# A change to a kernel

A Trainium2 kernel in raw Bass for eight cores. Each change is traced through the code before it is run; then its result is given, and at the end why.

## The inputs

From the reference program:

~~~python
kernel_name = 'mk_seq_preln_d1_jaxref_1024_325dd4'
def setup_inputs(seed: int = 0):
    np.random.seed(seed)
    _w = jnp.asarray
    def _L0_attn_setup():
        import jax, jax.numpy as jnp
        import numpy as np
        DIM = 1024
        HEADS = 16
        GROUPS = 4
        DIM_HEAD = 64
        INNER = HEADS * DIM_HEAD
        KV_DIM = 2 * DIM_HEAD * GROUPS
        B, N = (4, 2048)
        EPS = 1e-06
        def _layernorm(x, scale, bias, eps=EPS):
            mu = jnp.mean(x, axis=-1, keepdims=True)
            var = jnp.mean(jnp.square(x - mu), axis=-1, keepdims=True)
            return (x - mu) * jax.lax.rsqrt(var + eps) * scale + bias
        key = jax.random.key(seed)
        ks = jax.random.split(key, 10)
        lecun = lambda k, shape: jax.random.normal(k, shape, jnp.float32) * (1.0 / np.sqrt(shape[0]))
        return {'x': jax.random.normal(ks[0], (B, N, DIM), jnp.float32), 'ln_scale': jnp.ones((DIM,), jnp.float32), 'ln_bias': jnp.zeros((DIM,), jnp.float32), 'Wq': lecun(ks[1], (DIM, INNER)), 'Wkv': lecun(ks[2], (DIM, KV_DIM)), 'qn_scale': jnp.ones((DIM_HEAD,), jnp.float32), 'qn_bias': jnp.zeros((DIM_HEAD,), jnp.float32), 'kn_scale': jnp.ones((DIM_HEAD,), jnp.float32), 'kn_bias': jnp.zeros((DIM_HEAD,), jnp.float32), 'Wout': lecun(ks[3], (INNER, DIM))}
    _L0_attn_in = _L0_attn_setup()
    def _L0_ffn_setup():
        import jax, jax.numpy as jnp
        import numpy as np
        EMBED_DIM = 1024
        HIDDEN = 4 * EMBED_DIM
        BATCH, SEQ = (4, 4096)
        EPS = 1e-05
        def _quant_weight(w):
            s = jnp.clip(jnp.mean(jnp.abs(w)), EPS, None)
            wq = jnp.clip(jnp.round(w / s), -1.0, 1.0) * s
            return w + jax.lax.stop_gradient(wq - w)
        def _quant_act(x):
            scale = 127.0 / jnp.clip(jnp.max(jnp.abs(x), axis=-1, keepdims=True), EPS, None)
            xq = jnp.clip(jnp.round(x * scale), -128.0, 127.0) / scale
            return x + jax.lax.stop_gradient(xq - x)
        def _bitlinear(x, w):
            return jnp.einsum('bsi,oi->bso', _quant_act(x), _quant_weight(w))
        key = jax.random.key(seed)
        k1, k2, k3 = jax.random.split(key, 3)
        x = jax.random.normal(k1, (BATCH, SEQ, EMBED_DIM), dtype=jnp.float32)
        w1 = jax.random.normal(k2, (HIDDEN, EMBED_DIM), dtype=jnp.float32) * (1.0 / np.sqrt(EMBED_DIM))
        w2 = jax.random.normal(k3, (EMBED_DIM, HIDDEN), dtype=jnp.float32) * (1.0 / np.sqrt(HIDDEN))
        return {'x': x, 'w1': w1, 'w2': w2}
    _L0_ffn_in = _L0_ffn_setup()
    _d = {
        "L0_attn_x": _L0_attn_in["x"],
        "L0_attn_ln_scale": _L0_attn_in["ln_scale"],
        "L0_attn_ln_bias": _L0_attn_in["ln_bias"],
        "L0_attn_Wq": _L0_attn_in["Wq"],
        "L0_attn_Wkv": _L0_attn_in["Wkv"],
        "L0_attn_qn_scale": _L0_attn_in["qn_scale"],
        "L0_attn_qn_bias": _L0_attn_in["qn_bias"],
        "L0_attn_kn_scale": _L0_attn_in["kn_scale"],
        "L0_attn_kn_bias": _L0_attn_in["kn_bias"],
        "L0_attn_Wout": _L0_attn_in["Wout"],
        "L0_ffn_w1": _L0_ffn_in["w1"],
        "L0_ffn_w2": _L0_ffn_in["w2"],
    }
    _x0 = _d["L0_attn_x"]
    _d["L0_attn_x"] = jax.random.normal(jax.random.fold_in(jax.random.key(seed), 1), (16, 2048, 1024), dtype=_x0.dtype)
    del _x0
    return _d
~~~

## The kernel

This version passes the check below. Parts that the changes do not touch are left out, as marked.

~~~python
import numpy as np
import ml_dtypes
from contextlib import ExitStack
import concourse.bass as bass
import concourse.mybir as mybir
from concourse.bass_utils import run_bass_kernel_spmd
from concourse.alu_op_type import AluOpType as OP
F32 = mybir.dt.float32
BF16 = mybir.dt.bfloat16
F16 = mybir.dt.float16
F8 = mybir.dt.float8e4
AF = mybir.ActivationFunctionType
AX = mybir.AxisListType
NSEQ, N, D, NH, NG, DH, HID = 2, 2048, 1024, 16, 4, 64, 4096
NT = NSEQ * N // 128
NB = NSEQ * N // 512
RND = 1536.0
TABLES = "natural_log_exp_and_others"
SLOTS = {"SG": 6, "SH": 4, "LK": 8, "LX": 4, "LAO": 2, "OUT": 4}
DMA = ("CONST", "SG", "SH", "LK", "LX", "LAO", "AOS", "OUT", "SPL", "LXT", "WRO", "WRQ", "WQS", "WOS")
PE_JOBS = ("XT", "KV", "KT", "Q", "QT", "AT", "WO", "YT", "F1", "HT", "F2", "WS")
class Plan:
    def __init__(self):
        self.order = {e: [] for e in ("pe", "act", "dve", "pool", "sp")}
        self.count = {}
        self.value = {}
        self.bank = {}
        self.due = []
        self.now = 0
    def put(self, engine, kind, *ix):
        name = kind + (str(ix[-1] % SLOTS[kind]) if kind in SLOTS else "")
        self.count[name] = self.count.get(name, 0) + 1
        self.value[(kind, *ix)] = (name, self.count[name] * (16 if kind in DMA else 1))
        self.order[engine].append((kind, *ix))
        if kind in PE_JOBS:
            self.bank[(kind, *ix)] = len(self.bank)
    def at(self, delay, engine, kind, *ix):
        self.due.append((self.now + delay, engine, kind, *ix))
    def flush(self, until=None):
        left = []
        for k, (when, *job) in enumerate(self.due):
            if until is not None and tuple(until) in self.value:
                left = left + self.due[k:]
                break
            if when <= self.now or until is not None:
                self.put(*job)
            else:
                left.append((when, *job))
        self.due = left
    def need(self, *job):
        if job not in self.value:
            self.flush(until=job)
        assert job in self.value, job
def make_plan():
    pl = Plan()
    put, at = pl.put, pl.at
    def x_in(b):
        for T in range(4 * b, 4 * b + 4):
            put("sp", "LK", T)
            put("dve", "BN", T)
        put("act", "RX", b)
    def x_norm(b):
        for T in range(4 * b, 4 * b + 4):
            put("dve", "XN", T)
    def xt(b, j):
        put("pe", "XT", b, j)
        put("act" if b < 4 else "dve", "XTE", b, j)
        if j == 3 and b > 0:
            put("sp", "SPL", b)
    def kv(T):
        put("pe", "KV", T)
        put("act", "KVE", T)
        put("dve", "KSQ", T)
        put("dve", "KRD", T)
        if T % 4 == 3:
            put("act", "RK", T // 4)
            for t in range(T - 3, T + 1):
                put("dve", "KN", t)
    def kt(b):
        put("pe", "KT", b)
        put("dve", "KTE", b)
    def q(T, h):
        if T >= 2:
            pl.need("QN", T - 2)
        put("pe", "Q", T, h)
        put("dve", "QE", T, h)
        if h == 1:
            put("pool", "QSQ", T)
            at(1, "dve", "QRD", T)
            at(1, "act", "RQ", T)
            at(2, "dve", "QN", T)
    def qt(T):
        pl.need("QN", T)
        put("pe", "QT", T)
        put("dve", "QTE", T)
    def lao(T):
        put("sp", "LAO", T)
    def at_(T):
        put("pe", "AT", T)
        put("dve", "ATE", T)
    def wo(T, h):
        pl.need("LX", T)
        if T and h == 0:
            pl.need("YQ", T - 1)
        put("pe", "WO", T, h)
        put("dve", "WOE", T, h)
        if h == 1:
            put("dve", "BN3", T)
            at(1, "act", "R3", T)
            at(1, "dve", "YQ", T)
    def yt(T):
        pl.need("YQ", T)
        put("pe", "YT", T)
        put("dve", "YTE", T)
    def f1(T, n):
        if T and n == 0:
            pl.need("HQ", T - 1)
        put("pe", "F1", T, n)
        put("dve", "F1E", T, n)
        if n == 7:
            at(1, "act", "GEL", T)
            at(2, "dve", "HQ", T)
    def ht(T, j):
        pl.need("HQ", T)
        put("pe", "HT", T, j)
        put("dve", "HTE", T, j)
    def f2(T, h, k):
        if k == 0:
            put("pe", "F2", T, h)
        else:
            pl.order["pe"].append(("F2+", T, h, k))
        if k == 3:
            put("dve", "F2E", T, h)
            if h == 1:
                put("sp", "OUT", T)
                if T + 4 < NT:
                    at(1, "sp", "LX", T + 4)
    def F1(T):
        return [(2.0, f1, T, n) for n in range(8)]
    def F2(T):
        return [(2.0, f2, T, h, k) for h in (0, 1) for k in range(4)]
    def HT(T):
        return [(0.6, ht, T, j) for j in range(4)]
    def Q(T):
        return [(2.0, q, T, h) for h in (0, 1)]
    def WO(T):
        return [(2.0, wo, T, h) for h in (0, 1)]
    def sg_user(i):
        if i < 2:
            return ("dve", "WKC", i)
        if i < 6:
            return ("pool", "WQC", i - 2)
        if i < 10:
            return ("act", "WOC", i - 6)
        if i < 42:
            return ("act" if i % 2 else "dve", "WA" if i % 2 else "WD", (i - 10) // 16, (i - 10) % 16)
        return ("dve", "WT", 0, i - 42)
    def weights(i):
        if i < 58:
            job = sg_user(i)
            if job[1] == "WQC":
                put("dve", "WQM", job[2])
            put(*job)
            if job[1] == "WQC" and job[2] == 3:
                put("sp", "WQS", 0)
            if job[1] == "WOC" and job[2] == 3:
                put("sp", "WOS", 0)
            if i in (25, 41):
                put("pe", "WS", job[2])
                put("dve", "WSE", job[2])
            if i + 6 < 58:
                put("sp", "SG", i + 6)
            if i >= 54:
                put("sp", "SH", i - 54)
        else:
            r = i - 58
            put("dve", "WT", 1, r)
            if r + 4 < 16:
                put("sp", "SH", r + 4)
# ... lines 180 to 200 left out
        for T in range(4 * b, 4 * b + 4):
            kv(T)
        weights(2 + b)
        kt(b)
    for T in range(4):
        for h in (0, 1):
            q(T, h)
        if T > 1:
            qt(T - 2)
        for i in range(3):
            weights(6 + 3 * T + i)
    qt(2)
    qt(3)
    x_in(4)
    stream = 18
    tail = []
    for p in range(NB + 2):
        jobs = []
        if p == 0:
            for b in range(4, 8):
                jobs += [(0.0, x_norm, b)]
                if b < 7:
                    jobs += [(0.0, x_in, b + 1)]
                jobs += [(0.6, xt, b, j) for j in range(4)]
                jobs += [(2.0, kv, T) for T in range(4 * b, 4 * b + 4)]
                jobs += [(0.6, kt, b)]
        A = 4 * (p + 1)
        if p < 2:
            jobs += [(0.0, put, "sp", "LXT", p + 1)]
            jobs += Q(A) + Q(A + 1) + [(0.6, qt, A)] + Q(A + 2) + [(0.6, qt, A + 1)] + Q(A + 3)
            jobs += [(0.6, qt, A + 2), (0.6, qt, A + 3)]
            if p == 1:
                jobs += [(0.0, put, "sp", "WRO", 2), (0.0, lao, 0), (0.0, lao, 1)]
                jobs += [(0.0, put, "sp", "LX", t) for t in range(4)]
        else:
            T = 4 * (p - 2)
            jobs += tail[:4] + [(0.6, at_, T), (0.0, lao, T + 2)] + WO(T) + [(0.6, at_, T + 1), (0.0, lao, T + 3)]
            jobs += [(0.6, yt, T)] + WO(T + 1) + F1(T) + tail[4:] + [(0.6, at_, T + 2)]
            jobs += [(0.6, yt, T + 1)] + WO(T + 2) + F1(T + 1) + HT(T) + F2(T) + [(0.6, at_, T + 3)]
            jobs += [(0.6, yt, T + 2)] + WO(T + 3)
            if p < NB - 1:
                jobs += [(0.0, put, "sp", "WRQ", p), (0.0, put, "sp", "LXT", p + 1)]
            jobs += F1(T + 2) + HT(T + 1) + F2(T + 1) + [(0.6, yt, T + 3)]
            if p < NB - 1:
                jobs += Q(A) + Q(A + 1) + Q(A + 2) + [(0.6, qt, A)] + Q(A + 3) + [(0.6, qt, A + 1)]
                jobs += [(0.0, put, "sp", "WRO", p + 1)]
            jobs += F1(T + 3) + HT(T + 2) + F2(T + 2)
            if p < NB - 1:
                jobs += [(0.6, qt, A + 2), (0.6, qt, A + 3)]
            if p <= NB:
                jobs += [(0.0, lao, T + 4), (0.0, lao, T + 5)]
            jobs += HT(T + 3)
            tail = F2(T + 3)
            if p == NB + 1:
                jobs += tail
        total = sum(j[0] for j in jobs)
        pos, spent, granted = 0, 0.0, 0.0
        bonus = 5.0
        base = (total - (4 * bonus if 1 < p < NB else 0)) / 64
        for k in range(64):
            pl.now += 1
            gelu = any(d[2] == "GEL" and d[0] <= pl.now for d in pl.due)
            pl.flush()
            if p < 2 and k % 2 == 0 and stream < 74:
                weights(stream)
                stream += 1
            granted += base + (bonus if gelu and 1 < p < NB else 0.0)
            mid = (spent + granted) / 2
            last = k == 63
            if p < NB:
                i = 128 * p + 2 * k
                for kt2 in (i, i + 1):
                    put("pe", "S", kt2)
                    put("act", "EXP", kt2)
            while pos < len(jobs) and spent + jobs[pos][0] / 2 < mid:
                cost, fn, *args = jobs[pos]
                fn(*args)
                spent += cost
                pos += 1
            if p < NB or (p == NB and k == 0):
                for kt2 in (128 * p + 2 * k - 2, 128 * p + 2 * k - 1):
                    if kt2 >= 0:
                        put("pe", "PV", kt2)
                        if kt2 % 16 == 15:
                            put("dve", "NRM", kt2 // 16)
                        if kt2 % 128 == 127:
                            put("sp", "AOS", kt2 // 128)
            while pos < len(jobs) and (last or spent + jobs[pos][0] / 2 < granted):
                cost, fn, *args = jobs[pos]
                fn(*args)
                spent += cost
                pos += 1
        assert pos == len(jobs)
    pl.now += 9
    pl.flush()
    return pl
class Queue:
    def __init__(self, q, plan, sems):
        self.q, self.plan, self.sems, self.passed = q, plan, sems, {}
    def wait_ge(self, *job):
        name, value = self.plan.value[job]
        if self.passed.get(name, 0) < value:
            self.q.wait_ge(self.sems[name], value)
            self.passed[name] = value
def build_program(detect_races=True):
# ... lines 306 to 309 left out
    x_in = nc.dram_tensor("x", [NSEQ * N, D], F32, kind="ExternalInput").ap()
    wq_in = nc.dram_tensor("wq", [D, D], F32, kind="ExternalInput").ap()
    wkv_in = nc.dram_tensor("wkv", [D, 512], F32, kind="ExternalInput").ap()
    wout_in = nc.dram_tensor("wout", [D, D], F32, kind="ExternalInput").ap()
    w1t_in = nc.dram_tensor("w1t", [D, HID], F32, kind="ExternalInput").ap()
    w2t_in = nc.dram_tensor("w2t", [HID, D], F32, kind="ExternalInput").ap()
    ln2_in = nc.dram_tensor("ln2", [128, 16], F32, kind="ExternalInput").ap()
    qkn_in = nc.dram_tensor("qkn", [128, 4], F32, kind="ExternalInput").ap()
    qkr_in = nc.dram_tensor("qkr", [128, 256], F32, kind="ExternalInput").ap()
    idb_in = nc.dram_tensor("idb", [128, 128], BF16, kind="ExternalInput").ap()
    idh_in = nc.dram_tensor("idh", [128, 128], F16, kind="ExternalInput").ap()
    ones_in = nc.dram_tensor("ones", [128, 128], F32, kind="ExternalInput").ap()
    y_out = nc.dram_tensor("y", [NSEQ * N, D], F32, kind="ExternalOutput").ap()
    scr_x = nc.dram_tensor("scr_x", [NB, 128, 4096], BF16).ap()
    scr_ao = nc.dram_tensor("scr_ao", [NB, 128, 4096], BF16).ap()
    scr_wq = nc.dram_tensor("scr_wq", [128, 8192], BF16).ap()
    scr_wo = nc.dram_tensor("scr_wo", [128, 8192], BF16).ap()
    def sb(name, width, dt):
        return es.enter_context(nc.sbuf_tensor(name, [128, width], dt))[:]
    W1f = sb("W1", 8 * HID, F8)
    W1 = W1f.rearrange("p (c w) -> p c w", w=HID)
    WOB = W1f.bitcast(BF16)[:, 8192:16384]
    W2f = sb("W2", 32 * D, F8)
    W2 = W2f.rearrange("p (c w) -> p c w", w=D)
    WR = sb("WR", 8192, BF16)
    WRc = WR.rearrange("p (c w) -> p c w", w=D)
    K = sb("K", 2 * 2 * N, BF16).rearrange("p (s g n) -> p s g n", s=2, g=2)
    V = sb("V", 2 * 4 * 16 * 65, BF16).rearrange("p (s g k d) -> p s g k d", s=2, g=4, k=16)
    QB = [sb(f"QB{i}", 4096, BF16) for i in range(2)]
    QBc = [a.rearrange("p (c w) -> p c w", w=512) for a in QB]
    WKV = QBc[1]
    P = sb("P", 4 * 1024, BF16).rearrange("p (k w) -> p k w", w=1024)
    AOf = sb("AO", 4 * 1024, BF16)
    AO = AOf.rearrange("p (t w) -> p t w", w=1024)
    XS = sb("XS", 2 * 1024, F32).rearrange("p (k w) -> p k w", w=1024)
    XSb = XS.rearrange("p k w -> p (k w)").bitcast(BF16)
    AOL = XSb[:, 0:2048].rearrange("p (k w) -> p k w", w=1024)
    AOT = XSb[:, 2048:4096].rearrange("p (k c w) -> p k c w", k=2, c=8)
    XQ = sb("XQ", 1024, F32)
    X2 = sb("X2", 4 * 1024, F32).rearrange("p (k w) -> p k w", w=1024)
    XC = sb("XC", 1024, F32)
    YB = sb("YB", 1024, F32)
    YQ = YB.bitcast(F16)[:, 0:1024]
    YT = YB.bitcast(BF16)[:, 1024:2048].rearrange("p (c w) -> p c w", w=128)
    KR = YB.rearrange("p (k w) -> p k w", w=256)
    KS = XC.rearrange("p (k w) -> p k w", w=256)
    H = sb("H", HID, F32)
    HQ = sb("HQ", HID, F16)
    XN = HQ.bitcast(BF16).rearrange("p (t w) -> p t w", w=1024)
    HT = sb("HT", HID, BF16)
    HTc = HT.rearrange("p (c w) -> p c w", w=128)
    HTx = HT.rearrange("p (c w) -> p c w", w=512)
    SG = [W2f.bitcast(F32)[:, 2048 * k:2048 * k + 2048] for k in range(4)] + \
        [H[:, 2048 * k:2048 * k + 2048] for k in range(2)]
    SH = [SG[4], SG[5], HQ.bitcast(F32), HT.bitcast(F32)]
    XK = [X2[:, k] for k in range(4)] + [W1f.bitcast(F32)[:, 1024 * k:1024 * k + 1024] for k in range(4)]
    QH = sb("QH", 2 * 1024, BF16).rearrange("p (k w) -> p k w", w=1024)
    KH = QH[:, 0].rearrange("p (t w) -> p t w", w=256)
# ... lines 368 to 374 left out
    def col(name, width):
        cols[name] = sb("s_" + name, width, F32)
        return cols[name]
    cst = col("cst", 3)
    gtmp = AOf.bitcast(F32)[:, 256:512]
# ... lines 380 to 382 left out
    bs3 = col("bs3", 12)
    mvx = col("mvx", 2 * NT)
    rx = col("rx", NT)
    wsum = col("wsum", 32)
    wmean = col("wmean", 16)
# ... lines 388 to 393 left out
    den = col("den", 16)
    mv3 = col("mv3", 2 * NT)
    r3 = col("r3", NT)
    am3 = col("am3", NT)
    c1 = col("c1", NT)
    c2 = col("c2", NT)
    tmp = col("tmp", 8)
    PS = es.enter_context(nc.psum_tensor("PS", [128, 2 * 1024], F32))[:].rearrange("p (k w) -> p k w", w=1024)
    PV = es.enter_context(nc.psum_tensor("PV", [128, 1024], F32))[:]
    PA = es.enter_context(nc.psum_tensor("PA", [128, 1024], F32))[:]
    PVr = PV.rearrange("p (r w) -> p r w", w=512)
    def bank(dt, *job):
        k = pl.bank[job] % 2
        return PA[:, 512 * k:512 * k + 512] if dt == F32 else \
            PA.bitcast(dt)[:, 1024 * k:1024 * k + 1024]
    CONSUMER = {"XT": "XTE", "KV": "KVE", "KT": "KTE", "Q": "QE", "QT": "QTE", "AT": "ATE", "WO": "WOE",
                "YT": "YTE", "F1": "F1E", "HT": "HTE", "F2": "F2E", "WS": "WSE"}
    by_bank = {n: job for job, n in pl.bank.items()}
    sems = {name: es.enter_context(nc.semaphore("m_" + name)) for name in pl.count}
    vseq = es.enter_context(nc.semaphore("vseq"))
    aseq = es.enter_context(nc.semaphore("aseq"))
    blk = es.enter_context(nc.Block())
    @blk.sync
    def _(q):
        sp = Queue(q, pl, sems)
        for kind, *ix in pl.order["sp"]:
            if kind == "CONST":
                for dst, src in ((idb, idb_in), (idh, idh_in), (ones, ones_in), (ln2, ln2_in),
                                 (qkn, qkn_in), (qkr, qkr_in)):
                    q.dma_start(out=dst, in_=src).then_inc(sems["CONST"], 16)
            elif kind == "SG":
                i, = ix
                slot = SG[i % 6]
                if 6 <= i < 8:
                    sp.wait_ge("WKC", i - 6)
                elif 8 <= i < 12:
                    sp.wait_ge("WQC", i - 8)
                elif 12 <= i < 16:
                    sp.wait_ge("WOC", i - 12)
                elif 16 <= i < 48:
                    sp.wait_ge("WA" if i % 2 else "WD", (i - 16) // 16, (i - 16) % 16)
                elif i >= 48:
                    sp.wait_ge("WT", 0, i - 48)
# ... lines 437 to 440 left out
                elif i < 10 or 26 <= i < 42:
                    w_in, r = (wq_in, i - 2) if i < 6 else (wout_in, i - 6) if i < 10 else (w2t_in, i - 26)
                    q.dma_start(out=slot.rearrange("p (c w) -> p c w", w=1024),
                                in_=w_in[256 * r:256 * r + 256].rearrange("(c p) w -> p c w", p=128)
                                ).then_inc(sems[f"SG{i % 6}"], 16)
                else:
                    r = (i - 10) % 16
                    q.dma_start(out=slot, in_=w1t_in[128 * (r // 2):128 * (r // 2) + 128,
                                                     2048 * (r % 2):2048 * (r % 2) + 2048]
                                ).then_inc(sems[f"SG{i % 6}"], 16)
            elif kind == "SH":
# ... lines 452 to 456 left out
                elif r == 2:
                    sp.wait_ge("XT", 7, 3)
                else:
                    sp.wait_ge("SPL", 7)
                    sp.wait_ge("KV", 31)
# ... lines 462 to 464 left out
            elif kind == "LK":
                T, = ix
                if T >= 8:
                    sp.wait_ge("XN", T - 8)
                q.dma_start(out=XK[T % 8], in_=x_in[128 * T:128 * T + 128]).then_inc(sems[f"LK{T % 8}"], 16)
            elif kind == "LX":
                T, = ix
                if T >= 4:
                    sp.wait_ge("OUT", T - 4)
                else:
                    sp.wait_ge("XN", 31)
                q.dma_start(out=X2[:, T % 4], in_=x_in[128 * T:128 * T + 128]).then_inc(sems[f"LX{T % 4}"], 16)
            elif kind == "AOS":
                p, = ix
                sp.wait_ge("NRM", 8 * p + 7)
                q.dma_start(out=scr_ao[p], in_=AOf).then_inc(sems["AOS"], 16)
            elif kind == "LAO":
                T, = ix
                sp.wait_ge("AOS", T // 4)
                sp.wait_ge("QN", min(4 * (T // 4) + 11, NT - 1))
                if T >= 2:
                    sp.wait_ge("AT", T - 2)
                q.dma_start(out=AOL[:, T % 2], in_=scr_ao[T // 4, :, 1024 * (T % 4):1024 * (T % 4) + 1024]
                            ).then_inc(sems[f"LAO{T % 2}"], 16)
            elif kind == "SPL":
                b, = ix
                sp.wait_ge("XTE", b, 3)
                q.dma_start(out=scr_x[b], in_=HT).then_inc(sems["SPL"], 16)
            elif kind == "LXT":
                b, = ix
                sp.wait_ge("SPL", b)
                if b == 1:
                    sp.wait_ge("KV", 31)
                else:
                    sp.wait_ge("S", 128 * (b - 1) - 1)
                q.dma_start(out=QB[b % 2], in_=scr_x[b]).then_inc(sems["LXT"], 16)
            elif kind == "WQS":
                sp.wait_ge("WQC", 3)
                q.dma_start(out=scr_wq, in_=WR).then_inc(sems["WQS"], 16)
            elif kind == "WOS":
                sp.wait_ge("WOC", 3)
                q.dma_start(out=scr_wo, in_=WOB).then_inc(sems["WOS"], 16)
            elif kind == "WRO":
                p, = ix
                sp.wait_ge("WOS", 0)
                sp.wait_ge("WQS", 0)
                sp.wait_ge("Q", 4 * p + 3, 1)
                q.dma_start(out=WR, in_=scr_wo).then_inc(sems["WRO"], 16)
            elif kind == "WRQ":
                p, = ix
                sp.wait_ge("WO", 4 * p - 5, 1)
                q.dma_start(out=WR, in_=scr_wq).then_inc(sems["WRQ"], 16)
            elif kind == "OUT":
                T, = ix
                sp.wait_ge("F2E", T, 1)
                q.dma_start(out=y_out[128 * T:128 * T + 128], in_=X2[:, T % 4]).then_inc(sems[f"OUT{T % 4}"], 16)
        for T in range(NT - 4, NT):
            sp.wait_ge("OUT", T)
    @blk.tensor
    def _(q):
        pe = Queue(q, pl, sems)
        def free(kind, *ix):
            n = pl.bank[(kind, *ix)]
            if n >= 2:
                was, *wix = by_bank[n - 2]
                pe.wait_ge(CONSUMER[was], *wix)
        q.wait_ge(sems["CONST"], 96)
        for kind, *ix in pl.order["pe"]:
# ... lines 533 to 546 left out
            elif kind == "PV":
# ... lines 548 to 553 left out
                pe.wait_ge("ONES", 0)
                if kt == 0 and u:
                    pe.wait_ge("NRM", u - 1)
                for r in (0, 1):
                    for t in range(4):
                        ins = q.matmul(out=PVr[:, r, 65 * t:65 * t + 65],
                                       lhsT=P[:, i % 4, 512 * r + 128 * t:512 * r + 128 * t + 128],
                                       rhs=V[:, s, 2 * pr + r, kt], start=(kt == 0 and t == 0),
                                       stop=(kt == 15 and t == 3), skip_group_check=True)
                ins.then_inc(sems["PV"], 1)
            elif kind == "XT":
# ... lines 565 to 573 left out
            elif kind == "KV":
                T, = ix
# ... lines 576 to 579 left out
                o = bank(F32, "KV", T)
                xn = QBc[0] if b == 0 else HTx
                for c in range(8):
                    ins = q.matmul(out=o, lhsT=xn[:, c, 128 * t:128 * t + 128], rhs=WKV[:, c],
# ... lines 584 to 595 left out
            elif kind == "Q":
# ... lines 597 to 599 left out
                if p == 0:
                    pe.wait_ge("XTE", 0, 3)
                else:
                    pe.wait_ge("LXT", p)
                if p < 3:
                    pe.wait_ge("WQC", 3)
                else:
                    pe.wait_ge("WRQ", p - 1)
                o = bank(F32, "Q", T, h)
                for c in range(8):
                    ins = q.matmul(out=o, lhsT=QBc[p % 2][:, c, 128 * t:128 * t + 128],
                                   rhs=WRc[:, c, 512 * h:512 * h + 512], start=(c == 0), stop=(c == 7))
                ins.then_inc(sems["Q"], 1)
            elif kind == "QT":
                T, = ix
                free("QT", T)
                pe.wait_ge("QN", T)
                o = bank(BF16, "QT", T)
                for c in range(8):
                    ins = q.transpose(out=o[:, 128 * c:128 * c + 128], in_=QH[:, T % 2, 128 * c:128 * c + 128],
                                      identity=idb)
                ins.then_inc(sems["QT"], 1)
            elif kind == "AT":
                T, = ix
                free("AT", T)
                pe.wait_ge("LAO", T)
                o = bank(BF16, "AT", T)
                for c in range(8):
                    ins = q.transpose(out=o[:, 128 * c:128 * c + 128], in_=AOL[:, T % 2, 128 * c:128 * c + 128],
                                      identity=idb)
                ins.then_inc(sems["AT"], 1)
            elif kind == "WO":
                T, h = ix
                free("WO", T, h)
                pe.wait_ge("ATE", T)
                pe.wait_ge("WRO", min(T // 4 + 2, NB - 1))
                o = bank(F32, "WO", T, h)
                for c in range(8):
                    ins = q.matmul(out=o, lhsT=AOT[:, T % 2, c], rhs=WRc[:, c, 512 * h:512 * h + 512],
                                   start=(c == 0), stop=(c == 7))
                ins.then_inc(sems["WO"], 1)
            elif kind == "YT":
                T, = ix
                free("YT", T)
                pe.wait_ge("YQ", T)
                o = bank(F16, "YT", T)
                for c in range(8):
                    ins = q.transpose(out=o[:, 128 * c:128 * c + 128], in_=YQ[:, 128 * c:128 * c + 128],
                                      identity=idh)
                ins.then_inc(sems["YT"], 1)
            elif kind == "F1":
                T, n = ix
                free("F1", T, n)
                pe.wait_ge("YTE", T)
                pe.wait_ge("WT", 0, 15)
                o = bank(F32, "F1", T, n)
                for c in range(8):
                    ins = q.matmul(out=o, lhsT=YT[:, c], rhs=W1[:, c, 512 * n:512 * n + 512],
                                   start=(c == 0), stop=(c == 7))
                ins.then_inc(sems["F1"], 1)
            elif kind == "HT":
                T, j = ix
                free("HT", T, j)
                pe.wait_ge("HQ", T)
                o = bank(F16, "HT", T, j)
                for c in range(8):
                    ins = q.transpose(out=o[:, 128 * c:128 * c + 128],
                                      in_=HQ[:, 1024 * j + 128 * c:1024 * j + 128 * c + 128], identity=idh)
                ins.then_inc(sems["HT"], 1)
            elif kind in ("F2", "F2+"):
                T, h, k = (*ix, 0) if kind == "F2" else ix
                if k == 0:
                    free("F2", T, h)
                    pe.wait_ge("HTE", T, 3)
                    pe.wait_ge("WT", 1, 15)
                o = bank(F32, "F2", T, h)
                for c in range(8 * k, 8 * k + 8):
                    ins = q.matmul(out=o, lhsT=HTc[:, c], rhs=W2[:, c, 512 * h:512 * h + 512],
                                   start=(c == 0), stop=(c == 31))
                if k == 3:
                    ins.then_inc(sems["F2"], 1)
            elif kind == "WS":
                m, = ix
# ... lines 683 to 689 left out
    def _(q):
        act = Queue(q, pl, sems)
        seq = [0]
        def then(ins):
            ins.then_inc(aseq, 1)
            seq[0] += 1
            q.wait_ge(aseq, seq[0])
        for kind, *ix in pl.order["act"]:
# ... lines 698 to 705 left out
            elif kind == "GEL":
                T, = ix
# ... lines 708 to 723 left out
            elif kind == "XTE":
                b, j = ix
                act.wait_ge("XT", b, j)
                if j == 0 and b >= 2:
                    act.wait_ge("SPL", b - 1)
                    act.wait_ge("KV", 4 * b - 1)
                o = bank(BF16, "XT", b, j)
                xn = QBc[0] if b == 0 else HTx
                for k in (0, 1):
                    c = 2 * j + k
# ... lines 734 to 736 left out
            elif kind == "KVE":
                T, = ix
# ... lines 739 to 754 left out
            elif kind == "RQ":
                T, = ix
# ... lines 757 to 761 left out
            elif kind == "R3":
                T, = ix
# ... lines 764 to 780 left out
    def _(q):
        pool = Queue(q, pl, sems)
        for kind, *ix in pl.order["pool"]:
            if kind == "ONES":
                q.memset(wsum, 0.0)
                for k, v in enumerate((1e-11, 1e-6, 1e-5)):
                    q.memset(cst[:, k:k + 1], v)
                q.memset(V.rearrange("p s g k d -> p (s g k) d")[:, :, 64:65], 1.0).then_inc(sems["ONES"], 1)
            elif kind == "WQC":
                i, = ix
                pool.wait_ge("WQM", i)
                q.tensor_tensor(out=WR[:, 2048 * i:2048 * i + 2048].rearrange("p (g d) -> p g d", d=64),
                                in0=SG[2 + i].rearrange("p (g d) -> p g d", d=64),
                                in1=gmean[:, 32 * i:32 * i + 32].unsqueeze(2).broadcast_to([128, 32, 64]),
                                op=OP.subtract).then_inc(sems["WQC"], 1)
            elif kind == "QSQ":
                T, = ix
                pool.wait_ge("QE", T, 1)
                if T >= 1:
                    pool.wait_ge("QRD", T - 1)
                q.tensor_tensor(out=XQ, in0=XS[:, T % 2], in1=XS[:, T % 2],
                                op=OP.mult).then_inc(sems["QSQ"], 1)
    @blk.vector
    def _(q):
        dve = Queue(q, pl, sems)
        seq = [0]
        def then(ins):
            ins.then_inc(vseq, 1)
            seq[0] += 1
            q.wait_ge(vseq, seq[0])
        q.wait_ge(sems["CONST"], 96)
        for kind, *ix in pl.order["dve"]:
# ... lines 813 to 828 left out
            elif kind == "BND":
# ... lines 830 to 836 left out
                then(q.tensor_tensor(out=g[:, 1:3], in0=g[:, 1:3], in1=g[:, 1:3], op=OP.mult))
                q.tensor_reduce(out=gsum[:, 0:1], in_=g[:, 0], axis=AX.X, op=OP.max, apply_absolute_value=True)
                q.tensor_reduce(out=gsum[:, 3:4], in_=g[:, 3], axis=AX.X, op=OP.add, apply_absolute_value=True)
                q.tensor_reduce(out=gsum[:, 1:3], in_=g[:, 1:3], axis=AX.X, op=OP.add).then_inc(sems["BND"], 1)
# ... lines 841 to 849 left out
            elif kind == "BN":
                T, = ix
# ... lines 852 to 858 left out
            elif kind == "XN":
                T, = ix
# ... lines 861 to 867 left out
            elif kind == "XTE":
                b, j = ix
                dve.wait_ge("XT", b, j)
                if j == 0 and b >= 2:
                    dve.wait_ge("SPL", b - 1)
                    dve.wait_ge("KV", 4 * b - 1)
                o = bank(BF16, "XT", b, j)
                xn = QBc[0] if b == 0 else HTx
                for k in (0, 1):
                    c = 2 * j + k
# ... lines 878 to 880 left out
            elif kind == "KSQ":
                T, = ix
# ... lines 883 to 887 left out
            elif kind == "KRD":
                T, = ix
# ... lines 890 to 893 left out
            elif kind == "KN":
                T, = ix
                b, t = divmod(T, 4)
                dve.wait_ge("RK", b)
                dve.wait_ge("KVE", T)
                if t == 0 and b:
                    dve.wait_ge("KT", b - 1)
                if t == 0 and b == 4:
                    dve.wait_ge("QT", 3)
                k = b % 2 * 16 + 4 * t
# ... lines 904 to 906 left out
                                op=OP.mult).then_inc(sems["KN"], 1)
            elif kind == "KTE":
                b, = ix
                dve.wait_ge("KT", b)
                s, k = divmod(b, 4)
                q.tensor_scalar(out=K[:, s, :, 512 * k:512 * k + 512],
                                in0=bank(BF16, "KT", b).rearrange("p (g n) -> p g n", g=2),
                                scalar1=qkn[:, 2:3], scalar2=qkn[:, 3:4], op0=OP.mult,
                                op1=OP.add).then_inc(sems["KTE"], 1)
            elif kind == "QE":
                T, h = ix
                dve.wait_ge("Q", T, h)
                if T >= 2:
                    dve.wait_ge("QN", T - 2)
                if T >= 12:
                    dve.wait_ge("WO", 4 * (T // 4) - 9, 1)
                q.tensor_copy(out=XS[:, T % 2, 512 * h:512 * h + 512],
                              in_=bank(F32, "Q", T, h)).then_inc(sems["QE"], 1)
            elif kind == "QRD":
                T, = ix
                dve.wait_ge("QSQ", T)
                q.tensor_reduce(out=ssq[:, 16 * (T % 2):16 * (T % 2) + 16],
                                in_=XQ.rearrange("p (g d) -> p g d", d=64),
                                axis=AX.X, op=OP.add).then_inc(sems["QRD"], 1)
            elif kind == "QN":
                T, = ix
                dve.wait_ge("RQ", T)
                if T >= 2:
                    dve.wait_ge("QT", T - 2)
                if T < 8:
                    dve.wait_ge("KT", 4 * (T // 4) + 3)
                q.tensor_tensor(out=QH[:, T % 2].rearrange("p (g d) -> p g d", d=64),
                                in0=XS[:, T % 2].rearrange("p (g d) -> p g d", d=64),
                                in1=rq[:, 16 * (T % 2):16 * (T % 2) + 16].unsqueeze(2).broadcast_to([128, 16, 64]),
                                op=OP.mult).then_inc(sems["QN"], 1)
            elif kind == "QTE":
                T, = ix
                p, t = divmod(T, 4)
                dve.wait_ge("QT", T)
                if p == 0 and t == 0:
                    dve.wait_ge("KV", 3)
                q.tensor_scalar(out=QBc[p % 2][:, :, 128 * t:128 * t + 128],
                                in0=bank(BF16, "QT", T).rearrange("p (c w) -> p c w", w=128),
                                scalar1=qkn[:, 0:1], scalar2=qkn[:, 1:2], op0=OP.mult,
                                op1=OP.add).then_inc(sems["QTE"], 1)
            elif kind == "ATE":
                T, = ix
                dve.wait_ge("AT", T)
                dve.wait_ge("QN", min(4 * (T // 4) + 11, NT - 1))
                if T >= 2:
                    dve.wait_ge("WO", T - 2, 1)
                q.tensor_copy(out=AOT[:, T % 2], in_=bank(BF16, "AT", T).rearrange("p (c w) -> p c w", w=128)
                              ).then_inc(sems["ATE"], 1)
            elif kind == "WOE":
                T, h = ix
                dve.wait_ge("WO", T, h)
                dve.wait_ge("LX", T)
                q.tensor_tensor(out=X2[:, T % 4, 512 * h:512 * h + 512], in0=bank(F32, "WO", T, h),
                                in1=X2[:, T % 4, 512 * h:512 * h + 512], op=OP.add).then_inc(sems["WOE"], 1)
            elif kind == "BN3":
                T, = ix
                dve.wait_ge("WOE", T, 1)
                if T >= 1:
                    dve.wait_ge("YQ", T - 1)
# ... lines 971 to 973 left out
                then(q.tensor_scalar(out=XC, in0=X2[:, T % 4], scalar1=mv3[:, 2 * T:2 * T + 1], scalar2=None,
                                     op0=OP.subtract))
                q.tensor_reduce(out=am3[:, T:T + 1], in_=XC, axis=AX.X, op=OP.max,
                                apply_absolute_value=True).then_inc(sems["BN3"], 1)
            elif kind == "YQ":
                T, = ix
# ... lines 980 to 985 left out
                then(q.tensor_scalar(out=a, in0=am3[:, T:T + 1], scalar1=r3[:, T:T + 1], scalar2=1e-5,
                                     op0=OP.mult, op1=OP.max))
                q.tensor_scalar(out=c1[:, T:T + 1], in0=a, scalar1=wred[:, 2:3], scalar2=None, op0=OP.mult)
                then(q.reciprocal(out=tmp[:, 1:2], in_=a))
# ... lines 990 to 993 left out
            elif kind == "YTE":
                T, = ix
                dve.wait_ge("YT", T)
                if T >= 1:
                    dve.wait_ge("F1", T - 1, 7)
                q.tensor_scalar(out=YT, in0=bank(F16, "YT", T).rearrange("p (c w) -> p c w", w=128), scalar1=-RND,
                                scalar2=None, op0=OP.add).then_inc(sems["YTE"], 1)
            elif kind == "F1E":
                T, n = ix
                dve.wait_ge("F1", T, n)
                dve.wait_ge("YQ", T)
                if T >= 1:
                    dve.wait_ge("HQ", T - 1)
                dve.wait_ge("WT", 1, 15)
                q.tensor_scalar(out=H[:, 512 * n:512 * n + 512], in0=bank(F32, "F1", T, n), scalar1=c1[:, T:T + 1],
                                scalar2=None, op0=OP.mult).then_inc(sems["F1E"], 1)
            elif kind == "HQ":
                T, = ix
                dve.wait_ge("GEL", T)
                dve.wait_ge("WSE", 1)
                if T >= 1:
                    dve.wait_ge("HQ", T - 1)
                    dve.wait_ge("HT", T - 1, 3)
                else:
                    dve.wait_ge("XT", 7, 3)
                a = tmp[:, 4:5]
                then(q.tensor_reduce(out=a, in_=H, axis=AX.X, op=OP.max, apply_absolute_value=True))
                then(q.tensor_scalar(out=a, in0=a, scalar1=1e-5, scalar2=None, op0=OP.max))
                q.tensor_scalar(out=c2[:, T:T + 1], in0=a, scalar1=wred[:, 18:19], scalar2=None, op0=OP.mult)
                then(q.reciprocal(out=tmp[:, 5:6], in_=a))
# ... lines 1024 to 1026 left out
            elif kind == "HTE":
                T, j = ix
                dve.wait_ge("HT", T, j)
                if T >= 1:
                    dve.wait_ge("F2", T - 1, 1)
                else:
                    dve.wait_ge("SPL", 7)
                q.tensor_scalar(out=HT[:, 1024 * j:1024 * j + 1024], in0=bank(F16, "HT", T, j), scalar1=-RND,
                                scalar2=None, op0=OP.add).then_inc(sems["HTE"], 1)
            elif kind == "F2E":
                T, h = ix
                dve.wait_ge("F2", T, h)
                dve.wait_ge("HQ", T)
                q.scalar_tensor_tensor(out=X2[:, T % 4, 512 * h:512 * h + 512], in0=bank(F32, "F2", T, h),
                                       scalar=c2[:, T:T + 1], in1=X2[:, T % 4, 512 * h:512 * h + 512],
                                       op0=OP.mult, op1=OP.add).then_inc(sems["F2E"], 1)
# ... lines 1043 to 1103 left out
def head_order():
    out = []
    for c in range(8):
        a = c if c < 4 else c + 4
        out += list(range(64 * a, 64 * a + 64)) + list(range(64 * a + 256, 64 * a + 320))
    return np.array(out)
def make_inmaps(L):
# ... lines 1111 to 1114 left out
    shared = dict(
# ... lines 1116 to 1123 left out
        qkn=np.ascontiguousarray(np.stack([np.tile(a, 2) for a in norms], axis=1)),
        qkr=np.ascontiguousarray(np.tile(np.concatenate(norms)[None], (128, 1))),
# ... lines 1126 to 1135 left out
def kernel(**inputs):
    nc = build_program()
    maps = make_inmaps(inputs)
    res = run_bass_kernel_spmd(nc, maps, core_ids=list(range(8)))
    out = np.empty((16, N, D), dtype=np.float32)
    for core in range(8):
        out[2 * core:2 * core + 2] = res.results[core]["y"].reshape(NSEQ, N, D)
    return out
~~~

## The check

Each version is built for the chip and then run in the instruction-level simulator with its race detector on. The run must end, and the outputs must be finite and agree with the reference within bounds. A version can fail by a data race, a semaphore race, a deadlock, NaN or inf, wrong values, a read of memory that it has not written, or a refusal by the build. The simulator fills memory that was never written with NaN and refuses most reads of bytes that still belong to an earlier tile.

## Change 1, to the kernel above

~~~diff
--- before.py
+++ after.py
@@ -18,6 +18,8 @@
 TABLES = "natural_log_exp_and_others"
 SLOTS = {"SG": 6, "SH": 4, "LK": 8, "LX": 4, "LAO": 2, "OUT": 4}
 DMA = ("CONST", "SG", "SH", "LK", "LX", "LAO", "AOS", "OUT", "SPL", "LXT", "WRO", "WRQ", "WQS", "WOS")
+TILES = {2: (0, 5), 3: (5, 9), 4: (9, 13), 5: (13, 18), 6: (18, 22), 7: (22, 26), 8: (26, 32)}
+STAGE = {2: 1, 3: 6, 4: 10, 5: 14, 6: 19}
 PE_JOBS = ("XT", "KV", "KT", "Q", "QT", "AT", "WO", "YT", "F1", "HT", "F2", "WS")
 class Plan:
     def __init__(self):
@@ -213,8 +215,7 @@
     qt(3)
     x_in(4)
     stream = 18
-    tail = []
-    for p in range(NB + 2):
+    for p in range(NB + 1):
         jobs = []
         if p == 0:
             for b in range(4, 8):
@@ -230,33 +231,34 @@
             jobs += Q(A) + Q(A + 1) + [(0.6, qt, A)] + Q(A + 2) + [(0.6, qt, A + 1)] + Q(A + 3)
             jobs += [(0.6, qt, A + 2), (0.6, qt, A + 3)]
             if p == 1:
-                jobs += [(0.0, put, "sp", "WRO", 2), (0.0, lao, 0), (0.0, lao, 1)]
+                jobs += [(0.0, put, "sp", "WRO", 1), (0.0, lao, 0), (0.0, lao, 1)]
                 jobs += [(0.0, put, "sp", "LX", t) for t in range(4)]
         else:
-            T = 4 * (p - 2)
-            jobs += tail[:4] + [(0.6, at_, T), (0.0, lao, T + 2)] + WO(T) + [(0.6, at_, T + 1), (0.0, lao, T + 3)]
-            jobs += [(0.6, yt, T)] + WO(T + 1) + F1(T) + tail[4:] + [(0.6, at_, T + 2)]
-            jobs += [(0.6, yt, T + 1)] + WO(T + 2) + F1(T + 1) + HT(T) + F2(T) + [(0.6, at_, T + 3)]
-            jobs += [(0.6, yt, T + 2)] + WO(T + 3)
-            if p < NB - 1:
-                jobs += [(0.0, put, "sp", "WRQ", p), (0.0, put, "sp", "LXT", p + 1)]
-            jobs += F1(T + 2) + HT(T + 1) + F2(T + 1) + [(0.6, yt, T + 3)]
-            if p < NB - 1:
-                jobs += Q(A) + Q(A + 1) + Q(A + 2) + [(0.6, qt, A)] + Q(A + 3) + [(0.6, qt, A + 1)]
-                jobs += [(0.0, put, "sp", "WRO", p + 1)]
-            jobs += F1(T + 3) + HT(T + 2) + F2(T + 2)
-            if p < NB - 1:
-                jobs += [(0.6, qt, A + 2), (0.6, qt, A + 3)]
-            if p <= NB:
-                jobs += [(0.0, lao, T + 4), (0.0, lao, T + 5)]
-            jobs += HT(T + 3)
-            tail = F2(T + 3)
-            if p == NB + 1:
-                jobs += tail
+            for T in range(*TILES[p]):
+                if T == 0:
+                    jobs += [(0.6, at_, 0)] + WO(0)
+                jobs += [(0.6, yt, T)]
+                if T + 1 < NT:
+                    jobs += [(0.6, at_, T + 1)] + WO(T + 1)
+                stage = STAGE.get(p) == T
+                if stage:
+                    jobs += [(0.0, put, "sp", "WRQ", p), (0.0, put, "sp", "LXT", p + 1)]
+                jobs += F1(T)
+                if stage:
+                    jobs += HT(T - 1) + Q(A) + Q(A + 1) + Q(A + 2) + [(0.6, qt, A)] + Q(A + 3)
+                    jobs += [(0.0, put, "sp", "WRO", p), (0.6, qt, A + 1), (0.6, qt, A + 2)] + F2(T - 1)[:4] + [(0.6, qt, A + 3)]
+                    jobs += [(0.0, lao, T + 2)] + F2(T - 1)[4:]
+                else:
+                    if T + 2 < NT:
+                        jobs += [(0.0, lao, T + 2)]
+                    if T:
+                        jobs += HT(T - 1) + F2(T - 1)
+            if p == NB:
+                jobs += HT(NT - 1) + F2(NT - 1)
         total = sum(j[0] for j in jobs)
         pos, spent, granted = 0, 0.0, 0.0
         bonus = 5.0
-        base = (total - (4 * bonus if 1 < p < NB else 0)) / 64
+        base = (total - (TILES[p][1] - TILES[p][0]) * bonus if 1 < p < NB else total) / 64
         for k in range(64):
             pl.now += 1
             gelu = any(d[2] == "GEL" and d[0] <= pl.now for d in pl.due)
@@ -265,7 +267,7 @@
                 weights(stream)
                 stream += 1
             granted += base + (bonus if gelu and 1 < p < NB else 0.0)
-            mid = (spent + granted) / 2
+            mid = spent if 1 < p < NB and k == 0 else (spent + granted) / 2
             last = k == 63
             if p < NB:
                 i = 128 * p + 2 * k
@@ -413,6 +415,8 @@
     vseq = es.enter_context(nc.semaphore("vseq"))
     aseq = es.enter_context(nc.semaphore("aseq"))
     blk = es.enter_context(nc.Block())
+    def stages(T):
+        return max([2] + [p + 1 for p in STAGE if STAGE[p] + 2 <= T])
     @blk.sync
     def _(q):
         sp = Queue(q, pl, sems)
@@ -481,7 +485,7 @@
             elif kind == "LAO":
                 T, = ix
                 sp.wait_ge("AOS", T // 4)
-                sp.wait_ge("QN", min(4 * (T // 4) + 11, NT - 1))
+                sp.wait_ge("QN", 4 * stages(T) + 3)
                 if T >= 2:
                     sp.wait_ge("AT", T - 2)
                 q.dma_start(out=AOL[:, T % 2], in_=scr_ao[T // 4, :, 1024 * (T % 4):1024 * (T % 4) + 1024]
@@ -508,11 +512,11 @@
                 p, = ix
                 sp.wait_ge("WOS", 0)
                 sp.wait_ge("WQS", 0)
-                sp.wait_ge("Q", 4 * p + 3, 1)
+                sp.wait_ge("Q", 4 * p + 7, 1)
                 q.dma_start(out=WR, in_=scr_wo).then_inc(sems["WRO"], 16)
             elif kind == "WRQ":
                 p, = ix
-                sp.wait_ge("WO", 4 * p - 5, 1)
+                sp.wait_ge("WO", STAGE[p] + 1, 1)
                 q.dma_start(out=WR, in_=scr_wq).then_inc(sems["WRQ"], 16)
             elif kind == "OUT":
                 T, = ix
@@ -632,7 +636,7 @@
                 T, h = ix
                 free("WO", T, h)
                 pe.wait_ge("ATE", T)
-                pe.wait_ge("WRO", min(T // 4 + 2, NB - 1))
+                pe.wait_ge("WRO", stages(T) - 1)
                 o = bank(F32, "WO", T, h)
                 for c in range(8):
                     ins = q.matmul(out=o, lhsT=AOT[:, T % 2, c], rhs=WRc[:, c, 512 * h:512 * h + 512],
@@ -919,7 +923,7 @@
                 if T >= 2:
                     dve.wait_ge("QN", T - 2)
                 if T >= 12:
-                    dve.wait_ge("WO", 4 * (T // 4) - 9, 1)
+                    dve.wait_ge("WO", STAGE[T // 4 - 1] + 1, 1)
                 q.tensor_copy(out=XS[:, T % 2, 512 * h:512 * h + 512],
                               in_=bank(F32, "Q", T, h)).then_inc(sems["QE"], 1)
             elif kind == "QRD":
@@ -952,7 +956,7 @@
             elif kind == "ATE":
                 T, = ix
                 dve.wait_ge("AT", T)
-                dve.wait_ge("QN", min(4 * (T // 4) + 11, NT - 1))
+                dve.wait_ge("QN", 4 * stages(T) + 3)
                 if T >= 2:
                     dve.wait_ge("WO", T - 2, 1)
                 q.tensor_copy(out=AOT[:, T % 2], in_=bank(BF16, "AT", T).rearrange("p (c w) -> p c w", w=128)
~~~

### Trace

1. The hunks, in order.
   - `TILES` and `STAGE`: per-pass output tile ranges, and the tile at which the next Q block is built.
   - `range(NB + 1)`: NB is 8, so passes are 0..8. `tail` goes.
   - p == 1: `WRO` is keyed 1 instead of 2.
   - p >= 2: a new job list orders AT, WO, YT, F1, HT, F2, Q, QT, LAO, WRQ, LXT, WRO.
   - `base` subtracts the bonus per tile. `mid = spent` at k == 0 for passes 2..7.
   - `stages(T)` is new.
   - LAO and ATE wait on `QN` at `4 * stages(T) + 3`. They touch AOL and AOT, which are XS slots 0 and 1.
   - WRO waits on `Q` at `4 * p + 7`, WRQ on `WO` at `STAGE[p] + 1`, WO on `WRO` at `stages(T) - 1`. All concern WR.
   - QE waits on `WO` at `STAGE[T // 4 - 1] + 1`, before it writes XS.

2. Keys and ranges. TILES covers 0..31 without gap: 0-4, 5-8, 9-12, 13-17, 18-21, 22-25, 26-31. STAGE values 1, 6, 10, 14, 19 each lie inside their pass. `LXT` is put for b = 3..7 and `WRQ` for 2..6. Blocks 1 and 2 come from p = 0, 1. `WRO` keys are 1..6. `stages` gives 2 for T = 0..2, 3 for 3..7, 4 for 8..11, 5 for 12..15, 6 for 16..20, and 7 from 21. So WO uses WRO 1..6 and LAO uses QN 11..31, and all of these exist. `base` parses as `(total - n*bonus) if ... else total`, as meant.

3. WR contents. In pass 2 at T = 1 the plan is YT(1), AT(2), WO(2), WRQ 2, LXT 3, F1(1), HT(0), Q(12)..Q(15), with WRO 2 after Q(15).
   - WRQ 2 waits WO(2,1), the last reader of the Wout copy. WO(2) waited for WRO 1, because stages(2) is 2.
   - Q(12) waits WRQ 2 (`p - 1` with p = 3).
   - WRO 2 waits Q(15,1), since 4*2+7 = 15. WO(3) waits WRO 2.
   - The middle trip, p = 4, T = 10: WRQ 4 waits WO(11), Q(20..23) run, WRO 4 waits Q(23), and WO(12) waits WRO 4 (stages 5).
   - The last, p = 6, T = 19: WO(20), Q(28..31), WRO 6 on Q(31), WO(21) on WRO 6.
   - WRO 1 waits Q(11,1), and also WOS and WQS.
   Each DMA waits for the full completion count of what it depends on, which is the ordering the Trainium skill's DMA page asks for.

4. XS shared by Q and attention output. Can QE(12) and QE(13) overwrite AOL or AOT while they are live? QE(12) waits WO(2,1). That matmul waited ATE(2), which waited AT(2), which read AOL[0]. WO(1), the reader of AOT[1], is earlier on the same engine, where the skill says matmuls complete in order. LAO(3) is put after QT(15) and waits QN(15), and ATE(3) waits the same. LAO(2) was put in trip T = 0 and is consumed by AT(2) before WO(2). At T = 19, LAO(20) precedes the stage and LAO(21) waits QN(31). LAO(0) and LAO(1) wait QN(11), the last XS reader of p = 1. The exchange is closed both ways.

5. Can LAO stand on the SP queue ahead of the AOS it waits for? AOS(p-1) is put at tick k = 0 of pass p, after the first job loop of that tick. For p = 2..7 `mid = spent` makes `spent + cost/2 < mid` false even at zero cost, so no job precedes AOS. The largest LAO in pass p is the last T plus 2: 6, 10, 14, 19, 23, 27 for p = 2..7. These need AOS 1, 2, 3, 4, 5, 6, each put at the start of that pass. Pass 8 has the old `mid`: total is about 238, base about 3.7, mid about 1.9. YT(26) and AT(27) run first, and WO(27,0) fails at 1.2 + 1.0. LAO(28) stands behind F1(26), so after AOS 7. No cycle.

6. LAO(T+2) in a stage waits QN(A+3) and blocks SP. Everything QN(A+3) needs from SP is LXT and WRQ, put earlier, and `qt` of A+3 forced QN(A+3) into the plan first. OUT and LX come behind, and nothing earlier waits on them. WO(T+1) needs LX(T+1), put after F2(T-3), which belongs to trip T-2. X2 then holds tiles T-1, T and T+1 plus the incoming T+2: four slots, and LX waits OUT of its slot.

7. HQ(T) on the Vector engine waits HT(T-1,3). If HQ(T) were queued before HTE(T-1,0), then PE's HT(T-1,2) would wait for a bank whose consumer is behind HQ(T): a deadlock. Is it?
   - HQ(T) is due two ticks after F1(T,7), and HT(T-1) follows F1(T) directly, with only a zero-cost LAO between in a non-stage trip.
   - After F1(T,7) spent is below granted_k + 1. The last HT job needs spent + 2.1 below the next tick's grant, that is 3.1 of growth at most.
   - Pass 8 gives 3.7. Passes 2..7 give base (about 2.4 for p = 3) plus 5 from the GEL bonus.
   So all four HT jobs are put by tick k+1, and HQ(T) at k+2. At tick 63 `last` drains everything.
   - A forced flush could also bring HQ forward. Between F1(T,7) and HT(T-1,3) the only `need` is HQ(T-1), already set by `f1(T, 0)`. Q, YT and WO flushes come after HT.

8. The other single buffers.
   - YTE(T) waits F1(T-1,7), and `yt(T)` follows F1(T-1).
   - WO(T+1), whose YQ reuses YB, comes after YT(T). YQ's own waits are left out.
   - HTE(T-1) waits F2(T-2,1), put one trip before.
   - F1E(T) waits HQ(T-1).
   - HT(31) and F2(31) are appended at p = NB. HT(30) and F2(30) stand before them, so removing `tail` loses nothing, and OUT 28..31 are still awaited.

9. PA banks. `free` waits the consumer of job n-2, which is put with or right after its producer. F2's four chunks stay adjacent: `F2(T-1)[:4]` is exactly h = 0 and `[4:]` is h = 1, with QT(A+3) between two complete groups. No WS job falls in p >= 2, because the weight stream of 56 entries ends within the 64 slots of p = 0 and 1.

10. Q chain in a stage: Q(A), Q(A+1), Q(A+2), QT(A), Q(A+3), QT(A+1), QT(A+2), QT(A+3). QN(A+2) waits QT(A) and QN(A+3) waits QT(A+1). Does `need` force QN(A+3) in before QT(A+1) is put? `qt(A+1)` asks only for QN(A+1), already set by Q(A+3). QT(A+2) follows QT(A+1) on PE and needs QN(A+2), whose QT(A) is earlier. LXT(p+1) waits S(128p-1), the last use of that QB half. The S lines that wait on QTE are left out, but QT(A+3) stays inside pass p, before the next pass's S.

11. Weighing. No fault was met: the operands are unchanged and no memory is added. The riskiest new access is QE(12) and QE(13) writing over AOL and AOT at the early stage. It is closed by `dve.wait_ge("WO", STAGE[T // 4 - 1] + 1, 1)`, with `sp.wait_ge("QN", 4 * stages(T) + 3)` for the way back. The plan order has the waits traced above on jobs put earlier. What remains open is in left-out lines, among them those of GEL, YQ, S and NRM. The forecast is a pass.

Verdict before the run: it passes the check (chance of passing: 91 in 100).

### Result

The version passed the check. It also gave the right result on a Trainium2 chip.

## Why change 1 passed

A near version deadlocked:

~~~text
DeadlockException: Deadlock detected!
simulate(): machine quiescent with 5 timeline(s) still parked — deadlock:
  Core 0: DVE waits for PE, PE waits for ACT, ACT waits for DVE.
  Core 0: DVE is stuck at I-25231 (EventSemaphore, just before kernel.py:1025): m_HT (Sem183) is 0 and must be >= 4. PE I-5131 (Matmult, kernel.py:671) would add 1, but comes 107 instructions after I-5024, where PE is stuck; 127 more instructions would add to it.
[cut]
~~~

From that version to this one:

~~~diff
--- before.py
+++ after.py
@@ -246,7 +246,6 @@
                 jobs += F1(T)
                 if stage:
-                    jobs += Q(A) + Q(A + 1) + Q(A + 2) + [(0.6, qt, A)] + Q(A + 3) + [(0.6, qt, A + 1)]
-                    jobs += [(0.0, put, "sp", "WRO", p)]
-                    jobs += HT(T - 1) + [(0.6, qt, A + 2)] + F2(T - 1)[:4] + [(0.6, qt, A + 3)]
+                    jobs += HT(T - 1) + Q(A) + Q(A + 1) + Q(A + 2) + [(0.6, qt, A)] + Q(A + 3)
+                    jobs += [(0.0, put, "sp", "WRO", p), (0.6, qt, A + 1), (0.6, qt, A + 2)] + F2(T - 1)[:4] + [(0.6, qt, A + 3)]
                     jobs += [(0.0, lao, T + 2)] + F2(T - 1)[4:]
                 else:
~~~

The easiest place to break is the stage trip, where the next Q block shares the plan with HT of the previous tile. `f1` puts HQ(T) on the Vector queue two ticks after F1(T,7), or sooner if a `need` flushes it. HQ(T) carries `dve.wait_ge("HT", T - 1, 3)`. The code therefore needs the HT(T-1) jobs and their HTE consumers in the queues first. The line `jobs += HT(T - 1) + Q(A) + Q(A + 1) + ...` directly after `jobs += F1(T)` ensures it: four jobs of 0.6 fit into one tick's grant.

The near version put four Q tiles (cost 16) and two QT ahead of HT(T-1). One tick in pass 2 grants about 2.8 + 5, so HQ(1) came first. `pl.need("QN", T - 2)` inside Q(A+2) would also flush HQ(1), which stands earlier in `due`.

The message fits: `m_HT (Sem183) is 0 and must be >= 4` is HQ(1) waiting for HT(0,3), and the first HT increment lies 107 instructions behind I-5024, where PE is stuck. PE waits for ACT and ACT for DVE. Likely ACT waits for Vector work queued behind HQ(1), but the message names no job there.

The trace in hindsight. Step 7 decided it: it found the HQ-before-HT order as the possible deadlock and closed it by costs. The near version shows that this risk is real; there PE stopped before the first HT rather than at HT(T-1,2).

Step 5 is false in "total is about 238, base about 3.7, mid about 1.9": the pass 8 jobs sum to 251.4, so base is 3.93 and mid 1.96. WO(27,0) still fails at 2.2. Step 7 repeats it in "Pass 8 gives 3.7"; the value is 3.93, still above 3.1.

The left-out lines of GEL, YQ, S and NRM, left open in step 11, gave no fault in the simulator run or the chip run.

To carry over. When a planner emits some jobs after a delay, and a change moves long work between a producer and a delayed job on another queue, check that everything the delayed job waits for is planned before its due tick or before any forced flush.
